# A change to a kernel

A Trainium2 kernel in raw Bass. Each change is traced through the code before it is run; then its result is given, and at the end why.

## The inputs

From the reference program:

~~~python
kernel_name = 'mk_dlrm_tower_d1_rec_r8_7d7c2f'
~~~

The reference program's inputs, by name, type and shape:

~~~text
dense_ctx: float32 [512, 16]
ids: int32 [512, 40]
tbl_0: float32 [1000, 64]
tbl_1: float32 [125000, 64]
tbl_2: float32 [125000, 64]
tbl_3: float32 [1000, 64]
tbl_4: float32 [1000, 64]
tbl_5: float32 [125000, 64]
tbl_6: float32 [1250, 64]
tbl_7: float32 [12500, 64]
tbl_8: float32 [1000, 64]
tbl_9: float32 [1000, 64]
tbl_10: float32 [12500, 64]
tbl_11: float32 [12500, 64]
tbl_12: float32 [12500, 64]
tbl_13: float32 [12500, 64]
tbl_14: float32 [1250, 64]
tbl_15: float32 [1250, 64]
tbl_16: float32 [1000, 64]
tbl_17: float32 [12500, 64]
tbl_18: float32 [12500, 64]
tbl_19: float32 [1250, 64]
tbl_20: float32 [1000, 64]
tbl_21: float32 [12500, 64]
tbl_22: float32 [1250, 64]
tbl_23: float32 [1000, 64]
tbl_24: float32 [1000, 64]
tbl_25: float32 [1250, 64]
tbl_26: float32 [1000, 64]
tbl_27: float32 [1000, 64]
tbl_28: float32 [1000, 64]
tbl_29: float32 [1000, 64]
tbl_30: float32 [1000, 64]
tbl_31: float32 [1000, 64]
tbl_32: float32 [1000, 64]
tbl_33: float32 [1250, 64]
tbl_34: float32 [1000, 64]
tbl_35: float32 [1000, 64]
tbl_36: float32 [1250, 64]
tbl_37: float32 [1000, 64]
tbl_38: float32 [1000, 64]
tbl_39: float32 [1000, 64]
W_top1: float32 [796, 512]
b_top1: float32 [512]
W_top2: float32 [512, 256]
b_top2: float32 [256]
W_top3: float32 [256, 1]
L0_rec_W: float32 [780, 64, 64]
~~~

## The kernel

This version passes the check below.

~~~python
from contextlib import ExitStack
import numpy as np
import concourse.bass as bass
from concourse import mybir
P = 128
FIELDS = 40
D = 64
BATCH = 512
COUPLES = FIELDS // 2
TILES = COUPLES * COUPLES
DENSE = 16
SLOT_TILES = 2
SLOTS = TILES // SLOT_TILES
GROUP_TILES = 4
GROUPS = TILES // GROUP_TILES
GROUP_SLOTS = GROUP_TILES // SLOT_TILES
CHUNK_TILES = 8
CHUNKS = TILES // CHUNK_TILES
CHUNK_SLOTS = CHUNK_TILES // SLOT_TILES
CHUNK_COLS = CHUNK_TILES * P
Z_TILES = 64
Z_COUNT = -(-TILES // Z_TILES)
Z_GROUPS = Z_TILES // GROUP_TILES
QUAD = 32
DENSE_ROW = 3 * QUAD
H1, H2 = 512, 256
H1_TILES, H2_TILES = H1 // P, H2 // P
BATCH_TILES = BATCH // P
GATHER_RING = 4
PARTNER_RING = 4
RAW_RING = 3
SPLIT_RING = 4
U_RING = 2
PROD_RING = 4
T_RING = 2
Z_RING = 2
REDUCE_LAG = 4
LEAD_TILES = 6
LEAD_FROM = 7
GATHER_AHEAD = 2
VECTOR_CHUNKS = 12
F32 = mybir.dt.float32
F32R = mybir.dt.float32r
I32 = mybir.dt.int32
ALU = mybir.AluOpType
ACT = mybir.ActivationFunctionType
def couple_of(t):
    m = 0
    while (m + 1) * (m + 1) <= t:
        m += 1
    return m
def z_place(t):
    k, n = divmod(t, Z_TILES)
    groups = 4 if k < Z_COUNT - 1 else 3
    return k, n % groups, n // groups
def transposes_at(m):
    lead = LEAD_TILES if m >= LEAD_FROM else 0
    return max((m - 1) ** 2 if m else 0, m * m - lead)
def tower(nc, dense_t, ids, tables, w_pairs, w1, b1, w2, b2, w3, y):
    with ExitStack() as ctx:
        def sb(name, shape, dt=F32):
            return ctx.enter_context(nc.sbuf_tensor(name, shape, dt))
        def ps(name, shape):
            return ctx.enter_context(nc.psum_tensor(name, shape, F32))
        def sem(name):
            return ctx.enter_context(nc.semaphore(name))
        ids_sb = sb("ids_sb", [P, BATCH_TILES, FIELDS], I32)
        gathered = sb("gathered", [P, GATHER_RING, BATCH_TILES, 2 * D])
        partner = sb("partner", [P, PARTNER_RING, BATCH])
        mover = sb("mover", [P, FIELDS - 1, BATCH], F32R)
        w_raw = sb("w_raw", [P, RAW_RING, CHUNK_COLS])
        w_high = sb("w_high", [P, SPLIT_RING, CHUNK_COLS], F32R)
        w_low = sb("w_low", [P, SPLIT_RING, CHUNK_COLS], F32R)
        prod = sb("prod", [P, PROD_RING, SLOT_TILES, BATCH])
        z_sb = sb("z_sb", [P, Z_COUNT, BATCH])
        w1_sb = sb("w1_sb", [P, Z_COUNT, H1])
        w2_sb = sb("w2_sb", [P, H1_TILES, H2])
        w3_sb = sb("w3_sb", [P, H2_TILES])
        b1_sb = sb("b1_sb", [P, H1_TILES])
        b2_sb = sb("b2_sb", [P, H2_TILES])
        h1_sb = sb("h1_sb", [P, H1_TILES, BATCH])
        h2_sb = sb("h2_sb", [P, H2_TILES, BATCH])
        y_sb = sb("y_sb", [1, BATCH])
        identity = sb("identity", [P, P])
        selector = sb("selector", [P, 2 * QUAD - 2])
        u_ps = ps("u_ps", [P, U_RING * SLOT_TILES, BATCH])
        z_ps = ps("z_ps", [P, Z_RING, BATCH])
        t_ps = ps("t_ps", [P, T_RING, BATCH])
        last_z = (Z_COUNT - 1) % Z_RING
        h1_ps = [t_ps[:, 0, :], t_ps[:, 1, :], z_ps[:, 1 - last_z, :], u_ps[:, 0, :]]
        h2_ps = [u_ps[:, 1, :], u_ps[:, 2, :]]
        y_ps = u_ps[0:1, 3, :]
        ids_loaded = sem("ids_loaded")
        mlp_loaded = sem("mlp_loaded")
        dense_loaded = sem("dense_loaded")
        gather_landed = [sem(f"gather_landed{r}") for r in range(GATHER_RING)]
        w_loaded = [sem(f"w_loaded{r}") for r in range(RAW_RING)]
        identity_zeroed = sem("identity_zeroed")
        identity_ready = sem("identity_ready")
        selector_zeroed = sem("selector_zeroed")
        selector_ready = sem("selector_ready")
        dense_zeroed = sem("dense_zeroed")
        transposed = sem("transposed")
        partner_ready = sem("partner_ready")
        high_ready = sem("high_ready")
        low_ready = sem("low_ready")
        w_high_ready = sem("w_high_ready")
        w_low_vector = sem("w_low_vector")
        w_low_gpsimd = sem("w_low_gpsimd")
        u_ready = sem("u_ready")
        prod_ready = sem("prod_ready")
        sums_ready = sem("sums_ready")
        z_ready = sem("z_ready")
        h1_summed = sem("h1_summed")
        h1_ready = sem("h1_ready")
        h2_summed = sem("h2_summed")
        h2_ready = sem("h2_ready")
        y_summed = sem("y_summed")
        y_ready = sem("y_ready")
        y_stored = sem("y_stored")
        block = ctx.enter_context(nc.Block())
        def wait_low(eng, c):
            if c < VECTOR_CHUNKS:
                eng.wait_ge(w_low_vector, c + 1)
            else:
                eng.wait_ge(w_low_gpsimd, c - VECTOR_CHUNKS + 1)
        def slots_through_couple(m):
            return ((m + 1) ** 2 - 1) // SLOT_TILES + 1
        def chunk_at(c):
            return CHUNK_TILES * (c - SPLIT_RING + 1)
        split_steps = [(chunk_at(c), "split", c) for c in range(CHUNKS)]
        @block.sync
        def _(sp):
            sp.dma_start(ids_sb[:], ids.rearrange("(t p) f -> p t f", p=P)).then_inc(ids_loaded, 16)
            for c in range(CHUNKS):
                if c >= RAW_RING:
                    sp.wait_ge(w_high_ready, c - RAW_RING + 1)
                    wait_low(sp, c - RAW_RING)
                for half in range(2):
                    sp.dma_start(w_raw[half * D:(half + 1) * D, c % RAW_RING, :],
                                 w_pairs[c]).then_inc(w_loaded[c % RAW_RING], 16)
                if c == RAW_RING + 1:
                    sp.dma_start(w1_sb[:], w1.rearrange("k p n -> p k n")).then_inc(mlp_loaded, 16)
                    sp.dma_start(w2_sb[:], w2.rearrange("(k p) n -> p k n", p=P)).then_inc(mlp_loaded, 16)
                    sp.dma_start(w3_sb[:], w3).then_inc(mlp_loaded, 16)
                    sp.dma_start(b1_sb[:], b1).then_inc(mlp_loaded, 16)
                    sp.dma_start(b2_sb[:], b2).then_inc(mlp_loaded, 16)
                    sp.wait_ge(dense_zeroed, 1)
                    sp.dma_start(z_sb[DENSE_ROW:DENSE_ROW + DENSE, Z_COUNT - 1, :],
                                 dense_t).then_inc(dense_loaded, 16)
            sp.wait_ge(y_ready, 1)
            sp.dma_start(y.rearrange("b o -> o b"), y_sb[:]).then_inc(y_stored, 16)
            sp.wait_ge(y_stored, 16)
        @block.gpsimd
        def _(pool):
            def gather(m):
                if m >= GATHER_RING:
                    pool.wait_ge(transposed, m - GATHER_RING + 1)
                for f in range(2 * m, 2 * m + 2):
                    for bt in range(BATCH_TILES):
                        nc.gpsimd.indirect_dma_start(
                            out=gathered[:, m % GATHER_RING, bt, (f % 2) * D:(f % 2 + 1) * D],
                            out_offset=None,
                            in_=tables[f],
                            in_offset=bass.IndirectOffsetOnAxis(ap=ids_sb[:, bt, f:f + 1], axis=0),
                        ).then_inc(gather_landed[m % GATHER_RING], 16)
            def make_low(c):
                pool.wait_ge(w_high_ready, c + 1)
                nc.gpsimd.tensor_tensor(w_low[:, c % SPLIT_RING, :], w_raw[:, c % RAW_RING, :],
                                        w_high[:, c % SPLIT_RING, :].bitcast(F32),
                                        ALU.subtract).then_inc(w_low_gpsimd, 1)
            nc.gpsimd.memset(identity[:], 0.0).then_inc(identity_zeroed, 1)
            pool.wait_ge(identity_zeroed, 1)
            nc.gpsimd.affine_select(out=identity[:], in_=identity[:], compare_op=ALU.not_equal, fill=1.0,
                                    base=0, pattern=[[-1, P]], channel_multiplier=1).then_inc(identity_ready, 1)
            pool.wait_ge(ids_loaded, 16)
            steps = [(transposes_at(max(m - GATHER_AHEAD, 0)) - 1, "gather", m) for m in range(COUPLES)]
            steps += [s for s in split_steps if s[2] >= VECTOR_CHUNKS]
            for _, what, n in sorted(steps, key=lambda s: s[0]):
                if what == "gather":
                    gather(n)
                else:
                    make_low(n)
        @block.scalar
        def _(act):
            def make_high(c):
                act.wait_ge(w_loaded[c % RAW_RING], 32 * (c // RAW_RING + 1))
                if c >= SPLIT_RING:
                    act.wait_ge(u_ready, CHUNK_SLOTS * (c - SPLIT_RING + 1))
                nc.scalar.copy(w_high[:, c % SPLIT_RING, :], w_raw[:, c % RAW_RING, :]).then_inc(w_high_ready, 1)
            def take_couple(m):
                act.wait_ge(transposed, m + 1)
                if m >= PARTNER_RING:
                    act.wait_ge(prod_ready, slots_through_couple(m - PARTNER_RING))
                    act.wait_ge(low_ready, m - PARTNER_RING + 1)
                t = t_ps[:, m % T_RING, :]
                nc.scalar.copy(partner[:, m % PARTNER_RING, :], t).then_inc(partner_ready, 1)
                nc.scalar.copy(mover[0:D, 2 * m, :], t[0:D, :]).then_inc(high_ready, 1)
                if 2 * m + 1 < FIELDS - 1:
                    nc.scalar.copy(mover[D:P, 2 * m + 1, :], t[D:P, :]).then_inc(high_ready, 1)
            def take_z(k):
                act.wait_ge(sums_ready, min(Z_GROUPS * (k + 1), GROUPS))
                rows = P if k < Z_COUNT - 1 else DENSE_ROW
                nc.scalar.copy(z_sb[0:rows, k, :], z_ps[0:rows, k % Z_RING, :]).then_inc(z_ready, 1)
            steps = list(split_steps)
            steps += [(transposes_at(m) + 0.5, "couple", m) for m in range(COUPLES)]
            steps += [(Z_TILES * (k + 1) + SLOT_TILES * REDUCE_LAG, "z", k) for k in range(Z_COUNT - 1)]
            for _, what, n in sorted(steps, key=lambda s: s[0]):
                if what == "split":
                    make_high(n)
                elif what == "couple":
                    take_couple(n)
                else:
                    take_z(n)
            take_z(Z_COUNT - 1)
            act.wait_ge(mlp_loaded, 5 * 16)
            for n in range(H1_TILES):
                act.wait_ge(h1_summed, n + 1)
                nc.scalar.activation(h1_sb[:, n, :], h1_ps[n], ACT.Relu, bias=b1_sb[:, n:n + 1]).then_inc(h1_ready, 1)
            for n in range(H2_TILES):
                act.wait_ge(h2_summed, n + 1)
                nc.scalar.activation(h2_sb[:, n, :], h2_ps[n], ACT.Relu, bias=b2_sb[:, n:n + 1]).then_inc(h2_ready, 1)
            act.wait_ge(y_summed, 1)
            nc.scalar.copy(y_sb[:], y_ps).then_inc(y_ready, 1)
        @block.vector
        def _(dve):
            def multiply(s):
                first, last = (couple_of(t) for t in (SLOT_TILES * s, SLOT_TILES * s + 1))
                dve.wait_ge(partner_ready, last + 1)
                dve.wait_ge(u_ready, s + 1)
                if s >= PROD_RING:
                    dve.wait_ge(sums_ready, (s - PROD_RING) // GROUP_SLOTS + 1)
                r = first % PARTNER_RING
                if first == last:
                    by = partner[:, r, :].unsqueeze(1).to_broadcast([P, SLOT_TILES, BATCH])
                else:
                    by = partner[:, r:r + 2, :]
                u = SLOT_TILES * (s % U_RING)
                nc.vector.tensor_tensor(prod[:, s % PROD_RING, :, :], u_ps[:, u:u + SLOT_TILES, :], by,
                                        ALU.mult).then_inc(prod_ready, 1)
            def make_mover_low(m):
                dve.wait_ge(high_ready, min(2 * (m + 1), FIELDS - 1))
                raw = partner[:, m % PARTNER_RING, :]
                low = nc.vector.tensor_tensor(mover[D:P, 2 * m, :], raw[0:D, :],
                                              mover[0:D, 2 * m, :].bitcast(F32), ALU.subtract)
                if 2 * m + 1 < FIELDS - 1:
                    low = nc.vector.tensor_tensor(mover[0:D, 2 * m + 1, :], raw[D:P, :],
                                                  mover[D:P, 2 * m + 1, :].bitcast(F32), ALU.subtract)
                low.then_inc(low_ready, 1)
            def make_low(c):
                dve.wait_ge(w_high_ready, c + 1)
                nc.vector.tensor_tensor(w_low[:, c % SPLIT_RING, :], w_raw[:, c % RAW_RING, :],
                                        w_high[:, c % SPLIT_RING, :].bitcast(F32),
                                        ALU.subtract).then_inc(w_low_vector, 1)
            nc.vector.memset(selector[:], 0.0).then_inc(selector_zeroed, 1)
            dve.wait_ge(selector_zeroed, 1)
            for q in range(2):
                nc.vector.memset(selector[q * D:(q + 1) * D, QUAD - 2 + q:QUAD - 1 + q], 1.0).then_inc(selector_ready, 1)
            nc.vector.memset(z_sb[DENSE_ROW:P, Z_COUNT - 1, :], 0.0).then_inc(dense_zeroed, 1)
            steps = [s for s in split_steps if s[2] < VECTOR_CHUNKS]
            steps += [(transposes_at(m) + 0.6, "low", m) for m in range(COUPLES)]
            steps += [(SLOT_TILES * (s + 1), "multiply", s) for s in range(SLOTS)]
            for _, what, n in sorted(steps, key=lambda s: s[0]):
                if what == "split":
                    make_low(n)
                elif what == "low":
                    make_mover_low(n)
                else:
                    multiply(n)
        @block.tensor
        def _(pe):
            def transpose_couple(m):
                pe.wait_ge(gather_landed[m % GATHER_RING], 2 * BATCH_TILES * 16 * (m // GATHER_RING + 1))
                if m >= T_RING:
                    pe.wait_ge(high_ready, 2 * (m - T_RING + 1))
                for bt in range(BATCH_TILES):
                    last = nc.tensor.transpose(t_ps[:, m % T_RING, bt * P:(bt + 1) * P],
                                               gathered[:, m % GATHER_RING, bt, :], identity[:])
                last.then_inc(transposed, 1)
            def multiply(t):
                m = couple_of(t)
                i = t - m * m
                c, n = divmod(t, CHUNK_TILES)
                s, k = divmod(t, SLOT_TILES)
                if n == 0:
                    pe.wait_ge(w_high_ready, c + 1)
                    wait_low(pe, c)
                if i == 2 * m:
                    pe.wait_ge(low_ready, m + 1)
                if k == 0 and s >= U_RING:
                    pe.wait_ge(prod_ready, s - U_RING + 1)
                out = u_ps[:, SLOT_TILES * (s % U_RING) + k, :]
                cols = slice(n * P, (n + 1) * P)
                nc.tensor.matmul(out, w_high[:, c % SPLIT_RING, cols], mover[:, i, :], start=True, stop=False)
                last = nc.tensor.matmul(out, w_low[:, c % SPLIT_RING, cols], mover[:, i, :], start=False, stop=True)
                if k == SLOT_TILES - 1:
                    last.then_inc(u_ready, 1)
            def sum_group(g):
                pe.wait_ge(prod_ready, GROUP_SLOTS * (g + 1))
                for t in range(GROUP_TILES * g, GROUP_TILES * (g + 1)):
                    k, q, r = z_place(t)
                    if t % Z_TILES == 0 and k >= Z_RING:
                        pe.wait_ge(z_ready, k - Z_RING + 1)
                    final = r == z_rows[k, q] - 1
                    at = QUAD - 2 - 2 * r
                    last = nc.tensor.matmul(z_ps[QUAD * q:QUAD * (q + 1), k % Z_RING, :],
                                            selector[:, at:at + QUAD],
                                            prod[:, t // SLOT_TILES % PROD_RING, t % SLOT_TILES, :],
                                            start=(r == 0), stop=final)
                last.then_inc(sums_ready, 1)
            def layer1(k, n):
                return nc.tensor.matmul(h1_ps[n], w1_sb[:, k, n * P:(n + 1) * P], z_sb[:, k, :],
                                        start=(k == 0), stop=(k == Z_COUNT - 1))
            z_rows = {}
            for t in range(TILES):
                k, q, r = z_place(t)
                z_rows[k, q] = r + 1
            transpose_before = {}
            for m in range(COUPLES):
                transpose_before.setdefault(transposes_at(m), []).append(m)
            pe.wait_ge(identity_ready, 1)
            for t in range(TILES):
                for m in transpose_before.get(t, []):
                    transpose_couple(m)
                multiply(t)
                done = (t + 1) // SLOT_TILES - REDUCE_LAG
                if (t + 1) % GROUP_TILES == 0 and done >= 0:
                    if done == 0:
                        pe.wait_ge(selector_ready, 2)
                    sum_group(done // GROUP_SLOTS)
            pe.wait_ge(mlp_loaded, 5 * 16)
            pe.wait_ge(high_ready, FIELDS - 1)
            pe.wait_ge(z_ready, Z_COUNT - 1)
            for n in range(2):
                for k in range(Z_COUNT - 1):
                    layer1(k, n)
            sum_group(GROUPS - 1)
            for n in range(2, H1_TILES):
                for k in range(Z_COUNT - 1):
                    layer1(k, n)
            pe.wait_ge(dense_loaded, 16)
            pe.wait_ge(z_ready, Z_COUNT)
            for n in range(H1_TILES):
                layer1(Z_COUNT - 1, n).then_inc(h1_summed, 1)
            for k in range(H1_TILES):
                pe.wait_ge(h1_ready, k + 1)
                for n in range(H2_TILES):
                    last = nc.tensor.matmul(h2_ps[n], w2_sb[:, k, n * P:(n + 1) * P], h1_sb[:, k, :],
                                            start=(k == 0), stop=(k == H1_TILES - 1))
                    if k == H1_TILES - 1:
                        last.then_inc(h2_summed, 1)
            for k in range(H2_TILES):
                pe.wait_ge(h2_ready, k + 1)
                last = nc.tensor.matmul(y_ps, w3_sb[:, k:k + 1], h2_sb[:, k, :],
                                        start=(k == 0), stop=(k == H2_TILES - 1))
            last.then_inc(y_summed, 1)
def pair_index(i, j):
    return i * FIELDS - i * (i + 1) // 2 + j - i - 1
def kernel(**inputs):
    import concourse.bacc as bacc
    from concourse.bass_utils import run_bass_kernel_spmd
    w = np.asarray(inputs["L0_rec_W"])
    w_tiles = np.zeros((TILES, 2, D, D), w.dtype)
    w1 = np.asarray(inputs["W_top1"])
    w1_rows = np.zeros((Z_COUNT, P, H1), w1.dtype)
    for t in range(TILES):
        m = couple_of(t)
        i = t - m * m
        k, q, r = z_place(t)
        for side in range(2):
            j = 2 * m + side
            if i < j:
                w_tiles[t, side] = w[pair_index(i, j)]
                w1_rows[k, QUAD * q + 2 * r + side] = w1[pair_index(i, j)]
    w1_rows[Z_COUNT - 1, DENSE_ROW:DENSE_ROW + DENSE] = w1[-DENSE:]
    w_pairs = w_tiles.reshape(CHUNKS, CHUNK_TILES, 2, D, D).transpose(0, 3, 1, 2, 4).reshape(CHUNKS, D, CHUNK_COLS)
    arrays = {
        "dense_t": np.asarray(inputs["dense_ctx"]).T,
        "ids": np.asarray(inputs["ids"]),
        "w_pairs": w_pairs,
        "w1": w1_rows,
        "b1": np.asarray(inputs["b_top1"]).reshape(H1_TILES, P).T,
        "w2": np.asarray(inputs["W_top2"]),
        "b2": np.asarray(inputs["b_top2"]).reshape(H2_TILES, P).T,
        "w3": np.asarray(inputs["W_top3"]).reshape(H2_TILES, P).T,
    }
    for f in range(FIELDS):
        arrays[f"tbl_{f}"] = np.asarray(inputs[f"tbl_{f}"])
    arrays = {f"in_{name}": np.ascontiguousarray(a) for name, a in arrays.items()}
    nc = bacc.Bacc("TRN2", target_bir_lowering=False, num_devices=1)
    ap = {
        name[3:]: nc.dram_tensor(name, a.shape, mybir.dt.from_np(a.dtype), kind="ExternalInput").ap()
        for name, a in arrays.items()
    }
    y = nc.dram_tensor("out_y", (BATCH, 1), F32, kind="ExternalOutput").ap()
    tower(nc, ap["dense_t"], ap["ids"], [ap[f"tbl_{f}"] for f in range(FIELDS)], ap["w_pairs"],
          ap["w1"], ap["b1"], ap["w2"], ap["b2"], ap["w3"], y)
    result = run_bass_kernel_spmd(nc, [arrays], core_ids=[0])
    return result.results[0]["out_y"]
~~~

## The check

Each version is built for the chip and then run in the instruction-level simulator with its race detector on. The run must end, and the outputs must be finite and agree with the reference within bounds. A version can fail by a data race, a semaphore race, a deadlock, NaN or inf, wrong values, a read of memory that it has not written, or a refusal by the build. The simulator fills memory that was never written with NaN and refuses most reads of bytes that still belong to an earlier tile. The race detector takes semaphore waits and drains, with what follows from them, as order. Queue order serves between TensorE's matmuls and transposes, except in the row-tile case below; on another engine it does not order a compute instruction's write after an earlier compute instruction's read, whatever the distance. It also counts as data races, when nothing orders them, two engines on one PSUM bank and 32-partition quadrant, reads included; two matmuls from different row tiles of one tiling mode into one bank and quadrant; and two Pool instructions in which different Q7 cores both read or both write the same 16 partitions, the cores being counted from each operand's start partition. A wait on an engine's compute instruction covers its earlier compute instructions. Most reads of SBUF or PSUM bytes last written under another tensor's name are refused, padding included.

## Change 1, to the kernel above

~~~diff
--- before.py
+++ after.py
@@ -30,15 +30,23 @@
 PARTNER_RING = 4
 RAW_RING = 3
 SPLIT_RING = 4
-U_RING = 2
-PROD_RING = 4
-T_RING = 2
-Z_RING = 2
-REDUCE_LAG = 4
+U_RING = 3
+PROD_RING = 6
+Z_RING = 1
+HOT_RING = 2
+HOT_COUPLES = (0, 2, 3)
+HOT_ROWS = 1000
+HOT_TILES = 8
+HOT_P = HOT_ROWS // HOT_TILES
+HOT_LEAD = 4
+SUM_LAG = 6
 LEAD_TILES = 6
 LEAD_FROM = 7
 GATHER_AHEAD = 2
-VECTOR_CHUNKS = 12
+LOW_LATE = 3
+LOW_PARTS = 2
+GPSIMD_FROM = 12
+GPSIMD_EVERY = 1
 F32 = mybir.dt.float32
 F32R = mybir.dt.float32r
 I32 = mybir.dt.int32
@@ -53,10 +61,27 @@
     k, n = divmod(t, Z_TILES)
     groups = 4 if k < Z_COUNT - 1 else 3
     return k, n % groups, n // groups
+def hot_number(q):
+    return 2 * HOT_COUPLES.index(q // 2) + q % 2
+def gather_number(m):
+    return sum(x not in HOT_COUPLES for x in range(m))
+def by_gpsimd(c):
+    return c >= GPSIMD_FROM and (c - GPSIMD_FROM) % GPSIMD_EVERY == 0
+def low_count(c):
+    return sum(by_gpsimd(x) == by_gpsimd(c) for x in range(c + 1))
 def transposes_at(m):
     lead = LEAD_TILES if m >= LEAD_FROM else 0
     return max((m - 1) ** 2 if m else 0, m * m - lead)
-def tower(nc, dense_t, ids, tables, w_pairs, w1, b1, w2, b2, w3, y):
+def bank_steps():
+    steps = []
+    for m in range(COUPLES):
+        at = transposes_at(m)
+        if m in HOT_COUPLES:
+            steps += [(at - 2, "hot", 2 * m), (at - 1, "hot", 2 * m + 1), (at - 0.5, "pair", m)]
+        else:
+            steps.append((at, "couple", m))
+    return sorted(steps)
+def tower(nc, dense_t, ids, ids_t, tables, w_pairs, w1, b1, w2, b2, w3, y):
     with ExitStack() as ctx:
         def sb(name, shape, dt=F32):
             return ctx.enter_context(nc.sbuf_tensor(name, shape, dt))
@@ -78,18 +103,31 @@
         w3_sb = sb("w3_sb", [P, H2_TILES])
         b1_sb = sb("b1_sb", [P, H1_TILES])
         b2_sb = sb("b2_sb", [P, H2_TILES])
-        h1_sb = sb("h1_sb", [P, H1_TILES, BATCH])
-        h2_sb = sb("h2_sb", [P, H2_TILES, BATCH])
+        hidden = w_raw[:].rearrange("p r c -> p (r c)").rearrange("p (n b) -> p n b", b=BATCH)
+        h1_sb = hidden[:, 0:H1_TILES, :]
+        h2_sb = hidden[:, H1_TILES:H1_TILES + H2_TILES, :]
         y_sb = sb("y_sb", [1, BATCH])
+        halves_sum = sb("halves_sum", [P, 3 * D], F32R)
+        hot_row = sb("hot_row", [P, HOT_TILES])
+        hot_row_int = sb("hot_row_int", [P, HOT_TILES], I32)
+        hot_table = z_sb[:, 0:HOT_RING, :]
+        hot_ids = z_sb[:, HOT_RING:2 * HOT_RING, :].bitcast(I32)
+        top = FIELDS - 1
+        one_hot = [mover[:, top - HOT_TILES * (r + 1):top - HOT_TILES * r, :] for r in range(HOT_RING)]
+        top -= HOT_TILES * HOT_RING
+        hot_split = [mover[:, top - 2 * (r + 1):top - 2 * r, :].rearrange("p a (k c) -> p (a k) c", c=2 * D)
+                     for r in range(HOT_RING)]
         identity = sb("identity", [P, P])
         selector = sb("selector", [P, 2 * QUAD - 2])
         u_ps = ps("u_ps", [P, U_RING * SLOT_TILES, BATCH])
         z_ps = ps("z_ps", [P, Z_RING, BATCH])
-        t_ps = ps("t_ps", [P, T_RING, BATCH])
-        last_z = (Z_COUNT - 1) % Z_RING
-        h1_ps = [t_ps[:, 0, :], t_ps[:, 1, :], z_ps[:, 1 - last_z, :], u_ps[:, 0, :]]
-        h2_ps = [u_ps[:, 1, :], u_ps[:, 2, :]]
-        y_ps = u_ps[0:1, 3, :]
+        t_ps = ps("t_ps", [P, BATCH])
+        tail = [(s, u_ps[:, SLOT_TILES * (s % U_RING) + k, :]) for s in range(SLOTS - U_RING, SLOTS)
+                for k in range(SLOT_TILES)]
+        h1_ps = [t_ps[:, :]] + [bank for _, bank in tail[:3]]
+        left_at = [0] + [s + 1 for s, _ in tail[:3]]
+        h2_ps = [tail[3][1], tail[4][1]]
+        y_ps = tail[5][1][0:1, :]
         ids_loaded = sem("ids_loaded")
         mlp_loaded = sem("mlp_loaded")
         dense_loaded = sem("dense_loaded")
@@ -100,9 +138,16 @@
         selector_zeroed = sem("selector_zeroed")
         selector_ready = sem("selector_ready")
         dense_zeroed = sem("dense_zeroed")
-        transposed = sem("transposed")
+        bank_filled = sem("bank_filled")
+        bank_left = sem("bank_left")
+        hot_loaded = [sem(f"hot_loaded{r}") for r in range(HOT_RING)]
+        hot_rows_numbered = sem("hot_rows_numbered")
+        hot_rows_ready = sem("hot_rows_ready")
+        hot_high_ready = sem("hot_high_ready")
+        hot_ready = sem("hot_ready")
+        halves_zeroed = sem("halves_zeroed")
+        halves_ready = sem("halves_ready")
         partner_ready = sem("partner_ready")
-        high_ready = sem("high_ready")
         low_ready = sem("low_ready")
         w_high_ready = sem("w_high_ready")
         w_low_vector = sem("w_low_vector")
@@ -120,19 +165,53 @@
         y_stored = sem("y_stored")
         block = ctx.enter_context(nc.Block())
         def wait_low(eng, c):
-            if c < VECTOR_CHUNKS:
-                eng.wait_ge(w_low_vector, c + 1)
+            eng.wait_ge(w_low_gpsimd if by_gpsimd(c) else w_low_vector, LOW_PARTS * low_count(c))
+        gathered_couples = [m for m in range(COUPLES) if m not in HOT_COUPLES]
+        banked = bank_steps()
+        bank_number = {(kind, n): k for k, (_, kind, n) in enumerate(banked)}
+        def wait_bank_left(eng, k):
+            _, kind, n = banked[k]
+            if kind == "pair":
+                eng.wait_ge(partner_ready, n + 1)
             else:
-                eng.wait_ge(w_low_gpsimd, c - VECTOR_CHUNKS + 1)
+                eng.wait_ge(bank_left, sum(x[1] != "pair" for x in banked[:k + 1]))
+        def hot_ring_left(eng, n):
+            if n >= HOT_RING:
+                q = 2 * HOT_COUPLES[(n - HOT_RING) // 2] + n % 2
+                eng.wait_ge(bank_filled, bank_number["hot", q] + 1)
         def slots_through_couple(m):
             return ((m + 1) ** 2 - 1) // SLOT_TILES + 1
         def chunk_at(c):
             return CHUNK_TILES * (c - SPLIT_RING + 1)
         split_steps = [(chunk_at(c), "split", c) for c in range(CHUNKS)]
+        hot_steps = []
+        for m in HOT_COUPLES:
+            for q in (2 * m, 2 * m + 1):
+                at = banked[bank_number["hot", q]][0] - HOT_LEAD
+                if hot_number(q) >= HOT_RING:
+                    last = hot_number(q) - HOT_RING
+                    at = max(at, banked[bank_number["hot", 2 * HOT_COUPLES[last // 2] + last % 2]][0] + 0.1)
+                hot_steps.append((at, "hot table", q))
+        low_steps = [(chunk_at(c) + LOW_LATE * (part + 1), "split", (c, part))
+                     for c in range(CHUNKS) for part in range(LOW_PARTS)]
         @block.sync
         def _(sp):
+            def load_hot(q):
+                n = hot_number(q)
+                if n >= HOT_RING:
+                    sp.wait_ge(hot_ready, n - HOT_RING + 1)
+                r = n % HOT_RING
+                rows = tables[q].rearrange("(p k) d -> p (k d)", k=HOT_TILES)
+                for a, b in ((0, 112), (112, HOT_P)):
+                    sp.dma_start(hot_table[a:b, r, :], rows[a:b, :]).then_inc(hot_loaded[r], 16)
+                sp.dma_start(hot_ids[:, r, :], ids_t[q:q + 1, :].to_broadcast([P, BATCH])).then_inc(hot_loaded[r], 16)
             sp.dma_start(ids_sb[:], ids.rearrange("(t p) f -> p t f", p=P)).then_inc(ids_loaded, 16)
+            hot_fields = [q for _, _, q in hot_steps]
+            for q in hot_fields[:HOT_RING]:
+                load_hot(q)
             for c in range(CHUNKS):
+                if 0 < c <= len(hot_fields) - HOT_RING:
+                    load_hot(hot_fields[c + HOT_RING - 1])
                 if c >= RAW_RING:
                     sp.wait_ge(w_high_ready, c - RAW_RING + 1)
                     wait_low(sp, c - RAW_RING)
@@ -154,33 +233,38 @@
         @block.gpsimd
         def _(pool):
             def gather(m):
-                if m >= GATHER_RING:
-                    pool.wait_ge(transposed, m - GATHER_RING + 1)
+                r = gather_number(m) % GATHER_RING
+                if gather_number(m) >= GATHER_RING:
+                    last = gathered_couples[gather_number(m) - GATHER_RING]
+                    pool.wait_ge(bank_filled, bank_number["couple", last] + 1)
                 for f in range(2 * m, 2 * m + 2):
                     for bt in range(BATCH_TILES):
                         nc.gpsimd.indirect_dma_start(
-                            out=gathered[:, m % GATHER_RING, bt, (f % 2) * D:(f % 2 + 1) * D],
+                            out=gathered[:, r, bt, (f % 2) * D:(f % 2 + 1) * D],
                             out_offset=None,
                             in_=tables[f],
                             in_offset=bass.IndirectOffsetOnAxis(ap=ids_sb[:, bt, f:f + 1], axis=0),
-                        ).then_inc(gather_landed[m % GATHER_RING], 16)
-            def make_low(c):
+                        ).then_inc(gather_landed[r], 16)
+            def make_low(c, part):
                 pool.wait_ge(w_high_ready, c + 1)
-                nc.gpsimd.tensor_tensor(w_low[:, c % SPLIT_RING, :], w_raw[:, c % RAW_RING, :],
-                                        w_high[:, c % SPLIT_RING, :].bitcast(F32),
+                cols = slice(part * CHUNK_COLS // LOW_PARTS, (part + 1) * CHUNK_COLS // LOW_PARTS)
+                nc.gpsimd.tensor_tensor(w_low[:, c % SPLIT_RING, cols], w_raw[:, c % RAW_RING, cols],
+                                        w_high[:, c % SPLIT_RING, cols].bitcast(F32),
                                         ALU.subtract).then_inc(w_low_gpsimd, 1)
             nc.gpsimd.memset(identity[:], 0.0).then_inc(identity_zeroed, 1)
             pool.wait_ge(identity_zeroed, 1)
             nc.gpsimd.affine_select(out=identity[:], in_=identity[:], compare_op=ALU.not_equal, fill=1.0,
                                     base=0, pattern=[[-1, P]], channel_multiplier=1).then_inc(identity_ready, 1)
+            nc.gpsimd.iota(hot_row_int[:], pattern=[[1, HOT_TILES]], base=0,
+                           channel_multiplier=HOT_TILES).then_inc(hot_rows_numbered, 1)
             pool.wait_ge(ids_loaded, 16)
-            steps = [(transposes_at(max(m - GATHER_AHEAD, 0)) - 1, "gather", m) for m in range(COUPLES)]
-            steps += [s for s in split_steps if s[2] >= VECTOR_CHUNKS]
+            steps = [(transposes_at(max(m - GATHER_AHEAD, 0)) - 1, "gather", m) for m in gathered_couples]
+            steps += [s for s in low_steps if by_gpsimd(s[2][0])]
             for _, what, n in sorted(steps, key=lambda s: s[0]):
                 if what == "gather":
                     gather(n)
                 else:
-                    make_low(n)
+                    make_low(*n)
         @block.scalar
         def _(act):
             def make_high(c):
@@ -188,26 +272,47 @@
                 if c >= SPLIT_RING:
                     act.wait_ge(u_ready, CHUNK_SLOTS * (c - SPLIT_RING + 1))
                 nc.scalar.copy(w_high[:, c % SPLIT_RING, :], w_raw[:, c % RAW_RING, :]).then_inc(w_high_ready, 1)
+            def make_hot_high(q):
+                r = hot_number(q) % HOT_RING
+                act.wait_ge(hot_loaded[r], 3 * 16 * (hot_number(q) // HOT_RING + 1))
+                hot_ring_left(act, hot_number(q))
+                nc.scalar.copy(hot_split[r][0:HOT_P, :, 0:D],
+                               hot_table[0:HOT_P, r, :].rearrange("p (k d) -> p k d", d=D)).then_inc(hot_high_ready, 1)
+            def take_hot(q):
+                act.wait_ge(bank_filled, bank_number["hot", q] + 1)
+                nc.scalar.copy(mover[:, q, :], t_ps[:, :]).then_inc(bank_left, 1)
+            def take_partner(m):
+                if m >= PARTNER_RING:
+                    last = m - PARTNER_RING
+                    act.wait_ge(prod_ready, slots_through_couple(last))
+                    if last not in HOT_COUPLES:
+                        act.wait_ge(low_ready, gather_number(last) + 1)
+                return nc.scalar.copy(partner[:, m % PARTNER_RING, :], t_ps[:, :]).then_inc(partner_ready, 1)
+            def take_pair(m):
+                act.wait_ge(bank_filled, bank_number["pair", m] + 1)
+                take_partner(m)
             def take_couple(m):
-                act.wait_ge(transposed, m + 1)
-                if m >= PARTNER_RING:
-                    act.wait_ge(prod_ready, slots_through_couple(m - PARTNER_RING))
-                    act.wait_ge(low_ready, m - PARTNER_RING + 1)
-                t = t_ps[:, m % T_RING, :]
-                nc.scalar.copy(partner[:, m % PARTNER_RING, :], t).then_inc(partner_ready, 1)
-                nc.scalar.copy(mover[0:D, 2 * m, :], t[0:D, :]).then_inc(high_ready, 1)
+                act.wait_ge(bank_filled, bank_number["couple", m] + 1)
+                take_partner(m)
+                copy = nc.scalar.copy(mover[0:D, 2 * m, :], t_ps[0:D, :])
                 if 2 * m + 1 < FIELDS - 1:
-                    nc.scalar.copy(mover[D:P, 2 * m + 1, :], t[D:P, :]).then_inc(high_ready, 1)
+                    copy = nc.scalar.copy(mover[D:P, 2 * m + 1, :], t_ps[D:P, :])
+                copy.then_inc(bank_left, 1)
             def take_z(k):
                 act.wait_ge(sums_ready, min(Z_GROUPS * (k + 1), GROUPS))
                 rows = P if k < Z_COUNT - 1 else DENSE_ROW
                 nc.scalar.copy(z_sb[0:rows, k, :], z_ps[0:rows, k % Z_RING, :]).then_inc(z_ready, 1)
-            steps = list(split_steps)
-            steps += [(transposes_at(m) + 0.5, "couple", m) for m in range(COUPLES)]
-            steps += [(Z_TILES * (k + 1) + SLOT_TILES * REDUCE_LAG, "z", k) for k in range(Z_COUNT - 1)]
+            steps = split_steps + banked + hot_steps
+            steps += [(Z_TILES * (k + 1) + SLOT_TILES * (SUM_LAG - GROUP_SLOTS), "z", k) for k in range(Z_COUNT - 1)]
             for _, what, n in sorted(steps, key=lambda s: s[0]):
                 if what == "split":
                     make_high(n)
+                elif what == "hot table":
+                    make_hot_high(n)
+                elif what == "hot":
+                    take_hot(n)
+                elif what == "pair":
+                    take_pair(n)
                 elif what == "couple":
                     take_couple(n)
                 else:
@@ -239,7 +344,7 @@
                 nc.vector.tensor_tensor(prod[:, s % PROD_RING, :, :], u_ps[:, u:u + SLOT_TILES, :], by,
                                         ALU.mult).then_inc(prod_ready, 1)
             def make_mover_low(m):
-                dve.wait_ge(high_ready, min(2 * (m + 1), FIELDS - 1))
+                wait_bank_left(dve, bank_number["couple", m])
                 raw = partner[:, m % PARTNER_RING, :]
                 low = nc.vector.tensor_tensor(mover[D:P, 2 * m, :], raw[0:D, :],
                                               mover[0:D, 2 * m, :].bitcast(F32), ALU.subtract)
@@ -247,36 +352,76 @@
                     low = nc.vector.tensor_tensor(mover[0:D, 2 * m + 1, :], raw[D:P, :],
                                                   mover[D:P, 2 * m + 1, :].bitcast(F32), ALU.subtract)
                 low.then_inc(low_ready, 1)
-            def make_low(c):
+            def make_low(c, part):
                 dve.wait_ge(w_high_ready, c + 1)
-                nc.vector.tensor_tensor(w_low[:, c % SPLIT_RING, :], w_raw[:, c % RAW_RING, :],
-                                        w_high[:, c % SPLIT_RING, :].bitcast(F32),
+                cols = slice(part * CHUNK_COLS // LOW_PARTS, (part + 1) * CHUNK_COLS // LOW_PARTS)
+                nc.vector.tensor_tensor(w_low[:, c % SPLIT_RING, cols], w_raw[:, c % RAW_RING, cols],
+                                        w_high[:, c % SPLIT_RING, cols].bitcast(F32),
                                         ALU.subtract).then_inc(w_low_vector, 1)
+            def make_hot(q):
+                r = hot_number(q) % HOT_RING
+                hot_ring_left(dve, hot_number(q))
+                dve.wait_ge(hot_loaded[r], 3 * 16 * (hot_number(q) // HOT_RING + 1))
+                for k in range(HOT_TILES):
+                    nc.vector.tensor_scalar(one_hot[r][0:HOT_P, k, :], hot_ids[0:HOT_P, r, :],
+                                            hot_row[0:HOT_P, k:k + 1], None, ALU.is_equal)
+                dve.wait_ge(hot_high_ready, hot_number(q) + 1)
+                nc.vector.tensor_tensor(hot_split[r][0:HOT_P, :, D:2 * D],
+                                        hot_table[0:HOT_P, r, :].rearrange("p (k d) -> p k d", d=D),
+                                        hot_split[r][0:HOT_P, :, 0:D].bitcast(F32),
+                                        ALU.subtract).then_inc(hot_ready, 1)
+            dve.wait_ge(hot_rows_numbered, 1)
+            nc.vector.tensor_copy(hot_row[:], hot_row_int[:]).then_inc(hot_rows_ready, 1)
+            dve.wait_ge(identity_ready, 1)
+            nc.vector.memset(halves_sum[:].bitcast(F32), 0.0).then_inc(halves_zeroed, 1)
+            dve.wait_ge(halves_zeroed, 1)
+            for q in range(2):
+                half = slice(q * D, (q + 1) * D)
+                nc.vector.tensor_copy(halves_sum[half, D:2 * D], identity[half, half]).then_inc(halves_ready, 1)
+            dve.wait_ge(hot_rows_ready, 1)
             nc.vector.memset(selector[:], 0.0).then_inc(selector_zeroed, 1)
             dve.wait_ge(selector_zeroed, 1)
             for q in range(2):
                 nc.vector.memset(selector[q * D:(q + 1) * D, QUAD - 2 + q:QUAD - 1 + q], 1.0).then_inc(selector_ready, 1)
             nc.vector.memset(z_sb[DENSE_ROW:P, Z_COUNT - 1, :], 0.0).then_inc(dense_zeroed, 1)
-            steps = [s for s in split_steps if s[2] < VECTOR_CHUNKS]
-            steps += [(transposes_at(m) + 0.6, "low", m) for m in range(COUPLES)]
+            steps = [s for s in low_steps if not by_gpsimd(s[2][0])]
+            steps += hot_steps
+            steps += [(transposes_at(m) + 0.6, "low", m) for m in gathered_couples]
             steps += [(SLOT_TILES * (s + 1), "multiply", s) for s in range(SLOTS)]
             for _, what, n in sorted(steps, key=lambda s: s[0]):
                 if what == "split":
-                    make_low(n)
+                    make_low(*n)
+                elif what == "hot table":
+                    make_hot(n)
                 elif what == "low":
                     make_mover_low(n)
                 else:
                     multiply(n)
         @block.tensor
         def _(pe):
-            def transpose_couple(m):
-                pe.wait_ge(gather_landed[m % GATHER_RING], 2 * BATCH_TILES * 16 * (m // GATHER_RING + 1))
-                if m >= T_RING:
-                    pe.wait_ge(high_ready, 2 * (m - T_RING + 1))
-                for bt in range(BATCH_TILES):
-                    last = nc.tensor.transpose(t_ps[:, m % T_RING, bt * P:(bt + 1) * P],
-                                               gathered[:, m % GATHER_RING, bt, :], identity[:])
-                last.then_inc(transposed, 1)
+            def fill_bank(k):
+                _, kind, n = banked[k]
+                if kind == "couple":
+                    count = gather_number(n)
+                    r = count % GATHER_RING
+                    pe.wait_ge(gather_landed[r], 2 * BATCH_TILES * 16 * (count // GATHER_RING + 1))
+                elif kind == "hot":
+                    pe.wait_ge(hot_ready, hot_number(n) + 1)
+                if k:
+                    wait_bank_left(pe, k - 1)
+                if kind == "couple":
+                    for bt in range(BATCH_TILES):
+                        last = nc.tensor.transpose(t_ps[:, bt * P:(bt + 1) * P], gathered[:, r, bt, :], identity[:])
+                elif kind == "hot":
+                    r = hot_number(n) % HOT_RING
+                    for j in range(HOT_TILES):
+                        last = nc.tensor.matmul(t_ps[:, :], hot_split[r][0:HOT_P, j, :], one_hot[r][0:HOT_P, j, :],
+                                                start=(j == 0), stop=(j == HOT_TILES - 1))
+                else:
+                    for q in range(2):
+                        last = nc.tensor.matmul(t_ps[:, :], halves_sum[:, D - q * D:D - q * D + P],
+                                                mover[:, 2 * n + q, :], start=(q == 0), stop=(q == 1))
+                last.then_inc(bank_filled, 1)
             def multiply(t):
                 m = couple_of(t)
                 i = t - m * m
@@ -285,8 +430,8 @@
                 if n == 0:
                     pe.wait_ge(w_high_ready, c + 1)
                     wait_low(pe, c)
-                if i == 2 * m:
-                    pe.wait_ge(low_ready, m + 1)
+                if i == 2 * m and m not in HOT_COUPLES:
+                    pe.wait_ge(low_ready, gather_number(m) + 1)
                 if k == 0 and s >= U_RING:
                     pe.wait_ge(prod_ready, s - U_RING + 1)
                 out = u_ps[:, SLOT_TILES * (s % U_RING) + k, :]
@@ -315,29 +460,31 @@
             for t in range(TILES):
                 k, q, r = z_place(t)
                 z_rows[k, q] = r + 1
-            transpose_before = {}
-            for m in range(COUPLES):
-                transpose_before.setdefault(transposes_at(m), []).append(m)
             pe.wait_ge(identity_ready, 1)
+            pe.wait_ge(selector_ready, 2)
+            pe.wait_ge(halves_ready, 2)
+            next_group = 0
+            next_step = 0
             for t in range(TILES):
-                for m in transpose_before.get(t, []):
-                    transpose_couple(m)
+                while next_step < len(banked) and banked[next_step][0] <= t:
+                    fill_bank(next_step)
+                    next_step += 1
                 multiply(t)
-                done = (t + 1) // SLOT_TILES - REDUCE_LAG
-                if (t + 1) % GROUP_TILES == 0 and done >= 0:
-                    if done == 0:
-                        pe.wait_ge(selector_ready, 2)
-                    sum_group(done // GROUP_SLOTS)
+                while ((t + 1) % GROUP_TILES == 0 and (t + 1) // SLOT_TILES >= GROUP_SLOTS * next_group + SUM_LAG
+                       + GROUP_SLOTS * (next_group % Z_GROUPS == 0)):
+                    sum_group(next_group)
+                    next_group += 1
             pe.wait_ge(mlp_loaded, 5 * 16)
-            pe.wait_ge(high_ready, FIELDS - 1)
+            wait_bank_left(pe, len(banked) - 1)
             pe.wait_ge(z_ready, Z_COUNT - 1)
-            for n in range(2):
+            for n in range(H1_TILES):
+                if left_at[n]:
+                    pe.wait_ge(prod_ready, left_at[n])
                 for k in range(Z_COUNT - 1):
                     layer1(k, n)
-            sum_group(GROUPS - 1)
-            for n in range(2, H1_TILES):
-                for k in range(Z_COUNT - 1):
-                    layer1(k, n)
+                while next_group < GROUPS and GROUP_SLOTS * (next_group + 1) <= left_at[n] + 1:
+                    sum_group(next_group)
+                    next_group += 1
             pe.wait_ge(dense_loaded, 16)
             pe.wait_ge(z_ready, Z_COUNT)
             for n in range(H1_TILES):
@@ -359,6 +506,9 @@
 def kernel(**inputs):
     import concourse.bacc as bacc
     from concourse.bass_utils import run_bass_kernel_spmd
+    small = [f for f in range(FIELDS) if inputs[f"tbl_{f}"].shape[0] == HOT_ROWS][:2 * len(HOT_COUPLES)]
+    others = [f for f in range(FIELDS) if f not in small]
+    order = [(small if q // 2 in HOT_COUPLES else others).pop(0) for q in range(FIELDS)]
     w = np.asarray(inputs["L0_rec_W"])
     w_tiles = np.zeros((TILES, 2, D, D), w.dtype)
     w1 = np.asarray(inputs["W_top1"])
@@ -370,13 +520,16 @@
         for side in range(2):
             j = 2 * m + side
             if i < j:
-                w_tiles[t, side] = w[pair_index(i, j)]
-                w1_rows[k, QUAD * q + 2 * r + side] = w1[pair_index(i, j)]
+                a, b = order[i], order[j]
+                p = pair_index(min(a, b), max(a, b))
+                w_tiles[t, side] = w[p] if a < b else w[p].T
+                w1_rows[k, QUAD * q + 2 * r + side] = w1[p]
     w1_rows[Z_COUNT - 1, DENSE_ROW:DENSE_ROW + DENSE] = w1[-DENSE:]
     w_pairs = w_tiles.reshape(CHUNKS, CHUNK_TILES, 2, D, D).transpose(0, 3, 1, 2, 4).reshape(CHUNKS, D, CHUNK_COLS)
     arrays = {
         "dense_t": np.asarray(inputs["dense_ctx"]).T,
-        "ids": np.asarray(inputs["ids"]),
+        "ids": np.asarray(inputs["ids"])[:, order],
+        "ids_t": np.asarray(inputs["ids"])[:, order].T,
         "w_pairs": w_pairs,
         "w1": w1_rows,
         "b1": np.asarray(inputs["b_top1"]).reshape(H1_TILES, P).T,
@@ -393,7 +546,7 @@
         for name, a in arrays.items()
     }
     y = nc.dram_tensor("out_y", (BATCH, 1), F32, kind="ExternalOutput").ap()
-    tower(nc, ap["dense_t"], ap["ids"], [ap[f"tbl_{f}"] for f in range(FIELDS)], ap["w_pairs"],
+    tower(nc, ap["dense_t"], ap["ids"], ap["ids_t"], [ap[f"tbl_{f}"] for f in order], ap["w_pairs"],
           ap["w1"], ap["b1"], ap["w2"], ap["b2"], ap["w3"], y)
     result = run_bass_kernel_spmd(nc, [arrays], core_ids=[0])
     return result.results[0]["out_y"]
~~~

### Trace

1. The diff, in order:
   - Constants: U_RING 3, PROD_RING 6, Z_RING 1, HOT_*, SUM_LAG, LOW_LATE, LOW_PARTS, GPSIMD_FROM.
   - Helpers: `hot_number`, `gather_number`, `by_gpsimd`, `low_count`, `bank_steps`.
   - Storage: `h1_sb`/`h2_sb` move into `w_raw`. `hot_table`/`hot_ids` lie in `z_sb`. `one_hot`/`hot_split` lie at the end of `mover`. `halves_sum`, `hot_row`, `hot_row_int` are new. `t_ps` shrinks to one bank and the tail banks move.
   - Semaphores: `bank_filled`, `bank_left` and the hot and halves ones come; `transposed` and `high_ready` go.
   - Schedules: `hot_steps`, `low_steps`.
   - sync: `load_hot`, two before the chunk loop and four within it.
   - gpsimd: gathers renumbered, `make_low` in two parts, an iota.
   - scalar: `make_hot_high`, `take_hot`, `take_pair`, a new `take_couple`.
   - vector: `make_hot`, the halves setup, low parts.
   - tensor: `fill_bank`, new summing order, layer 1 waits.
   - host: fields permuted, `ids_t` added.

2. Space. PSUM: `u_ps` holds 3·2 = 6 banks, `z_ps` 1, `t_ps` 1, which is 8 of 8. SBUF grows by 8192 bytes (`prod`), 768 and small items, and loses 8192 + 4096 for `h1_sb` and `h2_sb`. The sum is about 203,000 bytes, against roughly 208 KiB usable. Both fit.

3. Shapes of the aliases. `one_hot[0]` is mover 31..38, `one_hot[1]` is 23..30, `hot_split[0]` is 21..22, `hot_split[1]` is 19..20. Each split is 2·512 = 1024 columns, viewed as 8 by 128. A hot table of 1000 rows gives 125 partitions by 8·64 = 512 columns, which is one `z_sb` slot. `w_raw` holds 3072 columns, six slots of 512, enough for 4 + 2 hidden tiles. All fit.

4. Bank order. `transposes_at(m)` is 0, 1, 4, 9, 16 for the first couples. `banked` begins: hot 0 at -2, hot 1 at -1, pair 0 at -0.5, couple 1 at 1, hot 4 at 2, hot 5 at 3, pair 2 at 3.5, hot 6 at 7, hot 7 at 8, pair 3 at 8.5, couple 4 at 16. `fill_bank(k)` waits until bank k-1 is left, so the one bank is serialised between PE and ACT.

5. `hot_steps` times: field 0 at -2-4 = -6; field 1 at -5; field 4 at max(-2, -1.9) = -1.9; field 5 at max(-1, -0.9) = -0.9; field 6 at 3; field 7 at 4. Can a hot field overwrite `one_hot` still in use? `hot_ring_left` waits for `bank_filled` of the field two earlier, which covers PE's reads. That closes.

6. SP's queue. It issues `ids`, then `load_hot(0)` and `load_hot(1)` with n = 0 and 1, which do not wait. At c = 0 the guard `0 < c` is false, and chunk 0 is loaded. At c = 1, `len(hot_fields) - HOT_RING` = 4, so `load_hot(hot_fields[2])`, field 4, runs first. Its number is 2, so `sp.wait_ge(hot_ready, n - HOT_RING + 1)` is a wait for `hot_ready` >= 1. Only afterwards come the chunk 1 DMAs that raise `w_loaded[1]`. Question: can field 0 be finished without chunk 1?

7. DVE's queue. `chunk_at(c)` = 8·(c-3), giving -24, -16, -8, 0. `low_steps` add 3 and 6: chunk 0 at -21 and -18, chunk 1 at -13 and -10, chunk 2 at -5 and -2. With GPSIMD_FROM = 12, all of these are DVE's. The sorted order is chunk 0 parts, chunk 1 parts, and only then "hot table" 0 at -6. Thus `make_low(1, 0)` with `dve.wait_ge(w_high_ready, 2)` stands ahead of `make_hot(0)`, whose last instruction carries `.then_inc(hot_ready, 1)`. No other line increments `hot_ready`.

8. ACT's queue. `steps = split_steps + banked + hot_steps` sorted gives split 0 at -24, split 1 at -16, split 2 at -8, hot table 0 at -6. `make_high(1)` begins with `act.wait_ge(w_loaded[1], 32 * 1)`. It is the instruction that would take `w_high_ready` to 2, and it also stands ahead of `make_hot_high(0)`, which raises `hot_high_ready`.

9. The cycle closes. SP holds chunk 1 until `hot_ready` = 1. DVE raises `hot_ready` only after it has passed `w_high_ready` >= 2. ACT raises that only after `w_loaded[1]` >= 32. That needs the chunk 1 DMAs still behind SP's wait. Each wait sits in one engine's in-order stream, so timing cannot break the loop. Could `w_loaded[1]` be raised from elsewhere? Only the chunk loop's DMA increments it, at c % 3 = 1, and the first such c is 1. The loop is certain.

10. What runs before the stall. DVE converts `hot_row_int` after `hot_rows_numbered`. It copies from `identity` into `halves_sum` after `identity_ready` and `halves_zeroed`. It writes `selector` behind `selector_zeroed`. The `z_sb[DENSE_ROW:P, 6, :]` memset touches neither `hot_table` nor `hot_ids`, slots 0 to 3. Chunk 0's split is ordered by `w_loaded[0]` and `w_high_ready`. Gathers of couples 1, 4, 5, 6 fill the four ring slots under `ids_loaded`. None of these conflicts. PE meanwhile waits on `hot_ready` >= 1 for bank 0.

11. Operand legality. The `is_equal` takes int32 input with an fp32 `[P, 1]` scalar; the Trainium skill's Vector page says streams are converted to fp32, and ids under 1000 are exact there. The hot matmul has K = 125 and 512 output columns, within one bank. `halves_sum` is cleared through a float32 view of an F32R tensor; whether a builder check minds is not shown, a small remaining chance of refusal.

12. Later places, briefly. The `z_sb` slots are overwritten by `take_z` only after PE sums that follow every hot fill. `mover` 19 and up are written from couple 9 on, behind `bank_filled`. The tail banks wait on `prod_ready` through `left_at`. These would matter only if the run got that far.

13. Weighing: the SP, ACT and DVE loop at chunk 1 and hot field 0 is met on every schedule, before the first matmul. A refusal over the F32R view is only possible. The forecast is that the run stops with engines waiting on one another.

Verdict before the run: it deadlocks (chance of passing: 3 in 100).

### Result

The version deadlocked.

~~~text
DeadlockException: Deadlock detected!
simulate(): machine quiescent with 38 timeline(s) still parked — deadlock:
  core 0 I-1188: parked on SemWait { wait: SyncWait { sync_type: semaphore, id: 127, ant_name: Some("w_high_ready"), wait_mode: sem_ge_imm, wait_value: Some(2), wait_reg: None }, receive_overhead_ns: 7 }
  core 0 I-2151: parked on SemWait { wait: SyncWait { sync_type: semaphore, id: 122, ant_name: Some("hot_ready"), wait_mode: sem_ge_imm, wait_value: Some(1), wait_reg: None }, receive_overhead_ns: 29 }
[cut]
~~~

## Trying a fix

Step 9 of the trace found this loop. The parked wait for `w_high_ready` 2 fits DVE's chunk 1 low part, and `hot_ready` 1 is awaited before field 4's load and bank 0. Hot reloads must follow chunk 2, because `make_high(2)` also precedes `make_hot_high(0)`.

~~~diff
--- before.py
+++ after.py
@@ -211,6 +211,6 @@
                 load_hot(q)
             for c in range(CHUNKS):
-                if 0 < c <= len(hot_fields) - HOT_RING:
-                    load_hot(hot_fields[c + HOT_RING - 1])
+                if RAW_RING <= c < RAW_RING + len(hot_fields) - HOT_RING:
+                    load_hot(hot_fields[c - RAW_RING + HOT_RING])
                 if c >= RAW_RING:
                     sp.wait_ge(w_high_ready, c - RAW_RING + 1)
~~~

Chunks 0 to 2 are now issued before the first waiting hot load, so fields 0 and 1 can finish. Fields 4, 5, 6 and 7 load before chunks 3, 4, 5 and 6. Field 7 must precede chunk 6, whose wait for chunk 3's low parts stands behind `make_hot(7)` on DVE; it does. No space or count changes. The main risk is a race or value error in the later stages that the deadlock hid. Chance of passing: 85 in 100.

The patched version passed the check.

The pass confirms that the loop is gone and that nothing behind it fails the check; the patched version was not run on a chip. It cures the fault by position alone: no wait is added or removed, and all six hot loads stay. Chunks 3 to 6 now each queue behind a hot load's wait, as chunks 1 to 4 did before the patch. The times in `hot_steps` are another place to mend, but field 0 alone is not enough: on ACT and DVE field 0 would have to stand ahead of chunk 1's split and field 1 ahead of chunk 2's, since field 5's load waits for `hot_ready` 2 ahead of chunk 2.

## Why change 1 failed

The deciding rule comes from the code: each engine meets its waits in the order of its own stream, so a wait put ahead of a load must be satisfiable without that load. Before the change, the waits ahead of SP's chunk loads were for the splits of the chunk three earlier, whose load was already issued, and one for `dense_zeroed`, which DVE raises before any chunk step. A chip would hang as well (not run); the Trainium skill's page on debugging hangs names unsatisfiable semaphore waits as a cause.

The trace in hindsight. The forecast was right, and steps 6 to 9 decided it. Recounted, the times, the mover ranges, the 8 PSUM banks and the total near 203,000 bytes hold. Step 12 is too wide in one place: `left_at` gives a `prod_ready` wait to the three banks of `tail[:3]` only, while the banks of `h2_ps` and `y_ps` are covered by the `prod_ready` wait in the last `sum_group`.

The message comes from `simulate()`, so the build went through, which settles step 11's doubt about a refusal over the F32R view. Step 12's later places were not reached in the failing run; the patched version ran through them and passed.

To carry over. When a load with a wait is inserted into a DMA queue ahead of another load, list each engine's sorted steps and check that the instruction raising that wait does not stand behind work needing the delayed load.
